# A change to a kernel

A Trainium2 kernel in Tile. Each change is traced through the code before it is run; then its result is given, and at the end why.

## The reference

~~~python
import numpy as np
import jax
import jax.numpy as jnp
def _softmax(x, axis=-1):
    return jax.nn.softmax(x, axis=axis)
def _gelu(x):
    return jax.nn.gelu(x, approximate=True)
def _silu(x):
    return jax.nn.silu(x)
def _sigmoid(x):
    return jax.nn.sigmoid(x)
def _layernorm(x, axis=-1, eps=1e-05):
    m = jnp.mean(x, axis=axis, keepdims=True)
    v = jnp.var(x, axis=axis, keepdims=True)
    return (x - m) / jnp.sqrt(v + eps)
def _scatter_add(tgt, idx, src, axis=0):
    return tgt.at[idx].add(src)
def _segment_sum(src, seg, n):
    return jax.ops.segment_sum(src, seg, n)
kernel_name = 'mk_adaln_ffn_d1_seqx_r4_4a0a41'
def setup_inputs(seed: int=0):
    np.random.seed(seed)
    _w = jnp.asarray
    def _rec_inputs():
        import jax
        import jax.numpy as jnp
        _rk = jax.random.key(seed)
        x = -7.109e-05 + 0.9999 * jax.random.normal(jax.random.fold_in(_rk, 1), (2, 1024, 256), jnp.float32)
        _lenS = 1024 - jax.random.randint(jax.random.fold_in(_rk, 7), (2,), 0, max(1, 1024 // 4) + 1, jnp.int32)
        _lenS2 = 1024 - jax.random.randint(jax.random.fold_in(_rk, 8), (2,), 0, max(1, 1024 // 4) + 1, jnp.int32)
        cond_1024 = 0.00191187 + 0.999416 * jax.random.normal(jax.random.fold_in(_rk, 11), (2, 256), jnp.float32)
        return (x, cond_1024)
    x, cond_1024 = _rec_inputs()
    def _L0_cond_setup():
        import jax, jax.numpy as jnp
        import numpy as np
        N, T, D, H = (64, 64, 256, 256)
        key = jax.random.key(seed)
        k1, k2, k3, k4 = jax.random.split(key, 4)
        x = jax.random.normal(k1, (N, T, D), dtype=jnp.float32)
        h0 = jax.random.normal(k2, (N, H), dtype=jnp.float32)
        Wx = jax.random.normal(k3, (D, H), dtype=jnp.float32) / jnp.sqrt(jnp.float32(D))
        Wh = jax.random.normal(k4, (H, H), dtype=jnp.float32) / jnp.sqrt(jnp.float32(H))
        b = jnp.zeros((H,), dtype=jnp.float32)
        return {'x': x, 'h0': h0, 'Wx': Wx, 'Wh': Wh, 'b': b}
    _L0_cond_all = _L0_cond_setup()
    _L0_cond_in = {k: v for k, v in _L0_cond_all.items() if k in ('Wx', 'Wh', 'b')}
    del _L0_cond_all
    def _L0_ffn_setup():
        import jax, jax.numpy as jnp
        import numpy as np
        B, S, H = (2, 512, 256)
        E, I, K = (8, 1024, 2)
        def _moe_forward(x, gate_w, wg, wu, wd):
            b, s, h = x.shape
            x_flat = x.reshape(-1, h)
            logits = x_flat @ gate_w.T
            top_v, top_i = jax.lax.top_k(logits, K)
            probs = jax.nn.softmax(top_v.astype(jnp.float32), axis=-1).astype(logits.dtype)
            one_hot = jax.nn.one_hot(top_i, E, dtype=probs.dtype)
            combine = jnp.einsum('tk,tke->et', probs, one_hot)
            def body(acc, ws):
                wge, wue, wde, we = ws
                hidden = jax.nn.silu(x_flat @ wge.T) * (x_flat @ wue.T)
                return (acc + we[:, None] * (hidden @ wde.T), None)
            out, _ = jax.lax.scan(body, jnp.zeros_like(x_flat), (wg, wu, wd, combine))
            return out.reshape(b, s, h)
        key = jax.random.key(seed)
        ks = jax.random.split(key, 5)
        scale_h = 1.0 / np.sqrt(H)
        scale_i = 1.0 / np.sqrt(I)
        x = jax.random.normal(ks[0], (B, S, H), dtype=jnp.float32)
        gate_w = jax.random.normal(ks[1], (E, H), dtype=jnp.float32) * scale_h
        wg = jax.random.normal(ks[2], (E, I, H), dtype=jnp.float32) * scale_h
        wu = jax.random.normal(ks[3], (E, I, H), dtype=jnp.float32) * scale_h
        wd = jax.random.normal(ks[4], (E, H, I), dtype=jnp.float32) * scale_i
        return {'x': x, 'gate_w': gate_w, 'wg': wg, 'wu': wu, 'wd': wd}
    _L0_ffn_all = _L0_ffn_setup()
    _L0_ffn_in = {k: v for k, v in _L0_ffn_all.items() if k in ('gate_w', 'wg', 'wu', 'wd')}
    del _L0_ffn_all
    return {'x': x, 'cond_1024': cond_1024, 'L0_cond_Wx': _L0_cond_in['Wx'], 'L0_cond_Wh': _L0_cond_in['Wh'], 'L0_cond_b': _L0_cond_in['b'], 'L0_ffn_gate_w': _L0_ffn_in['gate_w'], 'L0_ffn_wg': _L0_ffn_in['wg'], 'L0_ffn_wu': _L0_ffn_in['wu'], 'L0_ffn_wd': _L0_ffn_in['wd']}
def reference(x, cond_1024, L0_cond_Wx, L0_cond_Wh, L0_cond_b, L0_ffn_gate_w, L0_ffn_wg, L0_ffn_wu, L0_ffn_wd):
    import jax
    import jax.numpy as jnp
    def _L0_cond_ref(x, h0, Wx, Wh, b):
        import jax, jax.numpy as jnp
        import numpy as np
        N, T, D, H = (64, 64, 256, 256)
        xW = jnp.einsum('ntd,dh->nth', x, Wx) + b
        def step(prev_h, xw_t):
            next_h = jnp.tanh(xw_t + prev_h @ Wh)
            return (next_h, next_h)
        _, hs = jax.lax.scan(step, h0, jnp.swapaxes(xW, 0, 1))
        return jnp.swapaxes(hs, 0, 1)
    def _L0_ffn_ref(x, gate_w, wg, wu, wd):
        import jax, jax.numpy as jnp
        import numpy as np
        B, S, H = (2, 512, 256)
        E, I, K = (8, 1024, 2)
        def _moe_forward(x, gate_w, wg, wu, wd):
            b, s, h = x.shape
            x_flat = x.reshape(-1, h)
            logits = x_flat @ gate_w.T
            top_v, top_i = jax.lax.top_k(logits, K)
            probs = jax.nn.softmax(top_v.astype(jnp.float32), axis=-1).astype(logits.dtype)
            one_hot = jax.nn.one_hot(top_i, E, dtype=probs.dtype)
            combine = jnp.einsum('tk,tke->et', probs, one_hot)
            def body(acc, ws):
                wge, wue, wde, we = ws
                hidden = jax.nn.silu(x_flat @ wge.T) * (x_flat @ wue.T)
                return (acc + we[:, None] * (hidden @ wde.T), None)
            out, _ = jax.lax.scan(body, jnp.zeros_like(x_flat), (wg, wu, wd, combine))
            return out.reshape(b, s, h)
        return _moe_forward(x, gate_w, wg, wu, wd)
    x = x + _L0_ffn_ref(_L0_cond_ref(x, cond_1024, L0_cond_Wx, L0_cond_Wh, L0_cond_b), L0_ffn_gate_w, L0_ffn_wg, L0_ffn_wu, L0_ffn_wd)
    return x
_drawn_inputs = setup_inputs
def setup_inputs(seed=0):
    import zlib
    import numpy as np
    out = dict(_drawn_inputs(seed))
    spreads = {'L0_cond_b': (0.0, 0.1)}
    factors = {}
    for name, (base, spread) in spreads.items():
        noise = np.random.default_rng([zlib.crc32(name.encode()), seed]).standard_normal(out[name].shape)
        drawn = base * np.exp(spread * noise) if base else spread * noise
        out[name] = jnp.asarray(drawn.astype(out[name].dtype))
    for name, factor in factors.items():
        out[name] = (out[name] * factor).astype(out[name].dtype)
    return out
~~~

## The kernel

This version passes the check below.

~~~python
from contextlib import ExitStack
import concourse.bass as bass
import concourse.tile as tile
from concourse import mybir
from concourse.bass import ds
from concourse._compat import with_exitstack
F32 = mybir.dt.float32
F32R = mybir.dt.float32r
F16 = mybir.dt.float16
I32 = mybir.dt.int32
U32 = mybir.dt.uint32
AF = mybir.ActivationFunctionType
ALU = mybir.AluOpType
AX = mybir.AxisListType
PSUM = bass.MemoryType.PSUM
DRAM = bass.MemoryType.DRAM
P = 128
D = 256
NT = 2048
L = 16
R = 16
E = 8
FF = 1024
NIC = FF // P
SPE = NT // P
MT = 4
KO = 3
ROW = D + E
S0 = 8
S16 = 28
GRP = 4
NA = 8
ET = 2
PIECES = (4, 6, 8, 10, 12, 14)
TOL = 2.0**-18
SLOW = (0, 2)
class InOrder:
    def __init__(self, tc, engine):
        self.tc, self.engine = tc, engine
    def __getattr__(self, name):
        f = getattr(self.engine, name)
        return lambda *a, **k: self.tc.keep_in_program_order(f(*a, **k))
@with_exitstack
def rnn_moe(ctx, tc, xT, xrows, h0T, Wx, Wh, b, gw, W, out):
    nc = tc.nc
    pe = tc.keep_in_program_order
    vec, act, pool = (InOrder(tc, e) for e in (nc.vector, nc.scalar, nc.gpsimd))
    cst = ctx.enter_context(tc.tile_pool(name="cst", bufs=1))
    dram = ctx.enter_context(tc.tile_pool(name="dram", bufs=1, space=DRAM))
    ov = ctx.enter_context(tc.tile_pool(name="ov", bufs=1))
    wctx = ctx.enter_context(ExitStack())
    rows_d = dram.tile([NT, ROW], F32, name="rows_d")
    rows_e = dram.tile([NA * P, ROW], F32, name="rows_e")
    ig = cst.tile([P, 2, P + E], F32, name="ig")
    ident = cst.tile([P, P], F32, name="ident")
    iota_i = cst.tile([P, P], I32, name="iota_i")
    iota_f = cst.tile([P, P], F32, name="iota_f")
    part_i = cst.tile([P, R], I32, name="part_i")
    tokp1 = cst.tile([P, R], F32, name="tokp1")
    iota_m = cst.tile([P, P, 2 * GRP], F16, name="iota_m")
    tok16 = cst.tile([P, R, 2], F16, name="tok16")
    trash = cst.tile([P, E * SPE // MT, MT], F32, name="trash").rearrange("p a b -> p (a b)")
    trash_i = cst.tile([P, E * SPE // MT, MT], I32, name="trash_i")
    upper = cst.tile([P, P], F16, name="upper")
    ones16 = cst.tile([P, P], F16, name="ones16")
    base = cst.tile([P, E], F16, name="base")
    last = cst.tile([P, E, SPE - MT], F32, name="last")
    nc.gpsimd.iota(iota_i, pattern=[[1, P]], base=0, channel_multiplier=0)
    nc.gpsimd.iota(part_i, pattern=[[P, R]], base=1, channel_multiplier=1)
    nc.gpsimd.iota(trash_i, pattern=[[0, E * SPE // MT], [P, MT]], base=NT + 1, channel_multiplier=1)
    def constants(part):
        if part == 0:
            vec.tensor_copy(iota_f, iota_i)
            vec.tensor_copy(tokp1, part_i)
            vec.tensor_scalar(ident, iota_f, 1.0, tokp1[:, 0:1], ALU.add, ALU.is_equal)
        elif part == 1:
            vec.tensor_scalar(upper, iota_f, 1.0, tokp1[:, 0:1], ALU.add, ALU.is_gt)
            vec.tensor_copy(ig[:, 0, 0:P], ident)
            vec.tensor_copy(ig[:, 1, E : P + E], ident)
            vec.tensor_copy(iota_m, iota_f.unsqueeze(2).to_broadcast([P, P, 2 * GRP]))
        elif part == 2:
            vec.tensor_copy(tok16, tokp1.unsqueeze(2).to_broadcast([P, R, 2]))
            vec.tensor_copy(trash, trash_i.rearrange("p a b -> p (a b)"))
            vec.memset(ones16, 1.0)
            vec.tensor_scalar(base, iota_f[:, 0:E], float(SPE), None, ALU.mult)
        else:
            v = last.rearrange("p e t -> p (e t)")
            vec.tensor_scalar(v, iota_f[:, 0 : E * (SPE - MT)], float(P), float(MT * P), ALU.mult, ALU.add)
            vec.scalar_tensor_tensor(last, iota_f[:, 0:E].unsqueeze(2).to_broadcast([P, E, SPE - MT]), float(MT * P), last, ALU.mult, ALU.add)
    wpool = wctx.enter_context(tc.tile_pool(name="wpool", bufs=2))
    rawp = wctx.enter_context(tc.tile_pool(name="rawp", bufs=3))
    hidp = wctx.enter_context(tc.tile_pool(name="hidp", bufs=4))
    gp = wctx.enter_context(tc.tile_pool(name="gp", bufs=13))
    rt = wctx.enter_context(tc.tile_pool(name="rt", bufs=2))
    pgu = wctx.enter_context(tc.tile_pool(name="pgu", bufs=4, space=PSUM))
    ptp = wctx.enter_context(tc.tile_pool(name="ptp", bufs=2, space=PSUM))
    py = wctx.enter_context(tc.tile_pool(name="py", bufs=1, space=PSUM))
    def pgu_tile():
        return pgu.tile([P, 512], F32, name="pgu_t", tag="pgu")
    def ptr_tile():
        return ptp.tile([P, 512], F32, name="ptr", tag="ptr")
    def y_tile(i):
        return py.tile([P, 512], F32, name=f"yb{i}")
    def raw_tile():
        return rawp.tile([P, 2048], F32, name="raw", tag="raw")
    def split_tiles():
        t = {}
        for nm in ("gu_g", "gu_u"):
            t[nm] = [wpool.tile([P, 2, FF], F32R, name=f"{nm}{i}", tag=f"{nm}{i}") for i in range(2)]
        t["d"] = [wpool.tile([P, NIC, D], F32R, name=f"wd{i}", tag=f"wd{i}") for i in range(2)]
        return t
    def flat(t):
        return t.rearrange("p a c -> p (a c)")
    NAMES = ("gu_g", "gu_u", "d")
    def split_piece(t, raws, n, eng):
        c, o = n // 2, n % 2 * 1024
        hi, lo = (flat(v)[:, o : o + 1024] for v in t[NAMES[c]])
        raw = raws[c][:, o : o + 1024]
        pe(nc.scalar.copy(hi, raw))
        pe(eng.tensor_tensor(lo, raw, hi.bitcast(F32), ALU.subtract))
    inv = cst.tile([P, P], F32, name="inv")
    gidx = cst.tile([P, P], I32, name="gidx")
    sidx = cst.tile([P, P], I32, name="sidx")
    flags = cst.tile([P, 4], F32, name="flags")
    flags_i = cst.tile([P, 4], I32, name="flags_i")
    inv_e = cst.tile([P, ET], F32, name="inv_e")
    def gather_index(gi, v):
        vec.tensor_scalar(gi, v, -1.0, 0.0, ALU.add, ALU.max)
    def scatter_index(si, v, e_):
        vec.scalar_tensor_tensor(e_, v, 0.0, trash[:, 0 : v.shape[1]], ALU.is_equal, ALU.mult)
        vec.scalar_tensor_tensor(si, v, -1.0, e_, ALU.add, ALU.add)
    early = split_tiles()
    hall = [flat(t).bitcast(F32).rearrange("p (r c) -> p r c", r=R) for t in early["gu_g"]]
    xs = [flat(t).bitcast(F32) for t in early["gu_u"]]
    spare = [flat(t) for t in early["d"]]
    w_first = split_tiles()
    xp = wctx.enter_context(tc.tile_pool(name="xp", bufs=2))
    def token_parts(pool, n):
        return [pool.tile([P, 2, n * P], F32R, name=f"{nm}{n}") for nm in ("xhi", "xlo")]
    def transpose_tokens(x, tiles, which, ks, pt=None, engines=(nc.scalar, nc.vector)):
        n = len(ks) * len(which) * P
        pt = ptr_tile()[:, 0:n] if pt is None else pt[:, 0:n]
        pt = pt.rearrange("p (k i c) -> p k i c", k=len(ks), i=len(which))
        for m, k in enumerate(ks):
            for j, i in enumerate(which):
                pe(nc.tensor.transpose(pt[:, m, j, :], tiles[i][:, k * (P + E) : k * (P + E) + P], ident))
        c = slice(which[0] * P, (which[-1] + 1) * P)
        kk = slice(ks[0], ks[-1] + 1)
        pf = pt.rearrange("p k i c -> p k (i c)")
        hi, lo = (t[:, kk, c] for t in x)
        engines[0].copy(hi, pf)
        engines[1].tensor_tensor(lo, pf, hi.bitcast(F32), ALU.subtract)
    c1 = wctx.enter_context(ExitStack())
    rp = c1.enter_context(tc.tile_pool(name="rp", bufs=1))
    hp = c1.enter_context(tc.tile_pool(name="hp", bufs=3))
    rows2 = ov.tile([P, GRP * ROW], F32, name="rows2")
    wx = rp.tile([P, 2, D], F32, name="wx")
    wh = rp.tile([P, 2, D], F32, name="wh")
    bs = rp.tile([P, 2], F32, name="bs")
    h0 = rp.tile([P, 2, 2], F32, name="h0")
    zl = cst.tile([P, P], F32, name="zl")
    warm = rt.tile([P, 1], F32, name="warm")
    vec.memset(zl, 0.0)
    def load_x(eng, a, c):
        for k in range(2):
            eng.dma_start(xs[k][:, a:c], xT[k * P : (k + 1) * P, a:c])
    nc.sync.dma_start(wx, Wx.rearrange("(k p) h -> p k h", p=P))
    load_x(act, 1024, 1280)
    nc.sync.dma_start(bs, b.rearrange("(j p) -> p j", p=P))
    act.activation(warm, zl[:, 0:1], AF.Tanh)
    for c in range(4):
        constants(c)
    load_x(nc.sync, 1280, 1536)
    nc.sync.dma_start(h0, h0T.rearrange("(k p) b -> p k b", p=P))
    nc.sync.dma_start(wh, Wh.rearrange("(k p) h -> p k h", p=P))
    for a, c in ((1536, 2048), (0, 512), (512, 1024)):
        load_x(nc.sync, a, c)
    gwv = gw.rearrange("(k p) e -> p k e", p=P)
    nc.sync.dma_start(ig[:, 0, P : P + E], gwv[:, 0, :])
    nc.sync.dma_start(ig[:, 1, 0:E], gwv[:, 1, :])
    def start_output():
        nc.sync.dma_start(out[0:NT, :], xrows)
        nc.sync.dma_start(out[NT : NT + MT * P, :], xrows[0 : MT * P, :])
    wh16 = rp.tile([P, 2, D], F16, name="wh16")
    wxs = [rp.tile([P, 2, D], F32R, name=f"wx{i}") for i in range(2)]
    xparts = [
        [spare[0][:, o + i * 512 : o + (i + 1) * 512].rearrange("p (k t) -> p k t", k=2) for i in range(2)]
        for o in (0, 1024)
    ]
    xw = [
        hidp.tile([P, 512], F32R, name=nm, tag=nm).bitcast(F32).rearrange("p (j i t) -> p j i t", j=2, i=2)
        for nm in ("hh", "hl")
        for _ in range(4)
    ]
    acc = [[pgu_tile()[:, 0:P] for j in range(2)] for a in range(2)]
    pos_ps = y_tile(0)[:, 0 : (GRP + 1) * E].rearrange("p (i e) -> p i e", e=E)
    inv_ps = y_tile(1)[:, 0:P]
    def fl(t):
        return t.rearrange("p b q -> p (b q)")
    def bq(t):
        return t.rearrange("p (b q) -> p b q", b=2)
    for _ in range(2):
        for a in range(2):
            for j in range(2):
                pe(nc.tensor.matmul(acc[a][j], lhsT=zl, rhs=zl, start=True, stop=True, skip_group_check=True))
    order = [(S0 // 2 + m) % (R // 2) for m in range(R // 2)]
    def x_first(i):
        r = S0 + i
        pt = ptr_tile()[:, 0 : 2 * P].rearrange("p (j t) -> p j t", j=2)
        for j in range(2):
            for k in range(2):
                pe(nc.tensor.matmul(pt[:, j, :], lhsT=wx[:, k, j * P : (j + 1) * P], rhs=xs[k][:, r * P : (r + 1) * P], start=(k == 0), stop=(k == 1)))
        vec.tensor_tensor(xw[r // 2][:, :, i, :], pt, bs.unsqueeze(2).to_broadcast([P, 2, P]), ALU.add)
    def x_split(n, k, eng, low=pool):
        m = order[n]
        hi, lo = (t[:, k, :] for t in xparts[n % 2])
        x = xs[k][:, m * 2 * P : (m + 1) * 2 * P]
        (act.copy if eng is act else eng.tensor_copy)(hi, x)
        low.tensor_tensor(lo, x, hi.bitcast(F32), ALU.subtract)
    def x_product(n, j):
        m = order[n]
        pt = ptr_tile()[:, 0 : 2 * P]
        ops = [(wxs[a][:, k, j * P : (j + 1) * P], xparts[n % 2][c][:, k, :]) for k in range(2) for a, c in ((0, 0), (1, 0), (0, 1))]
        for i, (l, r) in enumerate(ops):
            pe(nc.tensor.matmul(pt, lhsT=l, rhs=r, start=(i == 0), stop=(i == len(ops) - 1)))
        return pt
    def x_store(n, j, pt):
        vec.tensor_scalar(xw[order[n]][:, j].rearrange("p i t -> p (i t)"), pt, bs[:, j : j + 1], None, ALU.add)
    def seed(s, fresh=None):
        sh = 3 - s // L
        r = s % L
        for j in range(2):
            to = bq(acc[s % 2][j])[:, :, sh:64]
            if j == 1 and fresh is not None:
                vec.tensor_scalar(to, bq(fresh[:, r % 2 * P : (r % 2 + 1) * P])[:, :, 0 : 64 - sh], bs[:, j : j + 1], None, ALU.add)
            else:
                copy = act.copy if j == 1 and s >= 50 else vec.tensor_copy
                copy(to, bq(xw[r // 2][:, j, r % 2, :])[:, :, 0 : 64 - sh])
    early_tiles, late_tiles = [], []
    NV = SPE - MT
    valid = ov.tile([P, E, NV], F32, name="valid")
    eq = ov.tile([P, P - ET], F32, name="eq")
    sel = ov.tile([P, R, E], F16, name="sel")
    hot_space = spare[1].bitcast(F16)
    groups = []
    for g in range(R // GRP):
        o = (g % 2) * 4 * GRP * P
        gr = {"r0": g * GRP, "n": GRP}
        space = rows2 if g == 2 else xs[g % 3 % 2][:, 0 : GRP * ROW]
        gr["rows"] = space.rearrange("p (i c) -> p i c", c=ROW)
        gr["am"], gr["bv"] = (hot_space[:, o + c * 2 * GRP * P : o + (c + 1) * 2 * GRP * P].rearrange("p (m i) -> p m i", m=P) for c in range(2))
        groups.append(gr)
    def route_tile(gr, r):
        i = r - gr["r0"]
        if i == 0:
            gr["mx"] = rt.tile([P, gr["n"], 8], F32, name="mx")
            gr["mi"] = rt.tile([P, gr["n"], 8], U32, name="mi")
        pt = ptr_tile()[:, 0:ROW]
        for k in range(2):
            pe(nc.tensor.matmul(pt[:, k * P : (k + 1) * P + E], lhsT=hall[k][:, r, :], rhs=ig[:, k, :], start=(k == 0), stop=(k == 1), skip_group_check=True))
        act.copy(gr["rows"][:, i, :], pt)
    def route_max(gr, r):
        i = r - gr["r0"]
        lg = gr["rows"][:, i, P : P + E]
        vec.max(gr["mx"][:, i, :], lg)
        vec.max_index(gr["mi"][:, i, :], gr["mx"][:, i, :], lg)
    def route_choice(gr):
        n = gr["n"]
        gr["oh"] = oh = rt.tile([P, n, 2, E], F32, name="oh")
        vec.tensor_tensor(
            oh,
            iota_f[:, 0:E].unsqueeze(1).unsqueeze(1).to_broadcast([P, n, 2, E]),
            gr["mi"][:, :, 0:2].unsqueeze(3).to_broadcast([P, n, 2, E]),
            ALU.is_equal,
        )
        vec.tensor_tensor(sel[:, gr["r0"] : gr["r0"] + n, :], oh[:, :, 0, :], oh[:, :, 1, :], ALU.add)
        gr["dl"] = dl = rt.tile([P, n], F32, name="dl")
        vec.tensor_tensor(dl, gr["mx"][:, :, 1], gr["mx"][:, :, 0], ALU.subtract)
    def rows_out(gr, cs):
        a, b = gr["r0"] * P, (gr["r0"] + gr["n"]) * P
        to = rows_e if b <= NA * P else rows_d
        for o, e in cs:
            nc.sync.dma_start(to[a:b, o:e].rearrange("(i p) c -> p i c", p=P), gr["rows"][:, :, o:e])
    def early_rows(g, eng):
        a, b = g * GRP * P, (g + 1) * GRP * P
        eng.dma_start(rows_d[a:b, :], rows_e[a:b, :])
    def route_exp(gr):
        gr["ex"] = rt.tile([P, gr["n"]], F32, name="ex")
        act.activation(gr["ex"], gr["dl"], AF.Exp)
    def route_position(gr):
        n, r0 = gr["n"], gr["r0"]
        w = n + 1
        ops = [(ones16, base.unsqueeze(1).to_broadcast([P, w, E]), pos_ps), (upper, sel[:, r0 : r0 + n, :], pos_ps[:, 0:n, :])]
        for r in range(r0 + n):
            m = max(0, r - r0 + 1)
            ops.append((ones16, sel[:, r : r + 1, :].to_broadcast([P, w - m, E]), pos_ps[:, m:w, :]))
        for m, (l, x, o) in enumerate(ops):
            pe(nc.tensor.matmul(
                o.rearrange("p i e -> p (i e)"), lhsT=l, rhs=x,
                start=(m == 0), stop=(m == len(ops) - 1), skip_group_check=True))
    def route_code(gr):
        n = gr["n"]
        rows = route_rows(gr)
        tmp = rt.tile([P, n, 2, E], F32, name="tmp")
        next(rows)
        vec.tensor_tensor(tmp, gr["oh"], pos_ps[:, 0:n, :].unsqueeze(2).to_broadcast([P, n, 2, E]), ALU.mult)
        code = rt.tile([P, n, 2], F32, name="code")
        next(rows)
        vec.tensor_reduce(code, tmp, AX.X, ALU.add)
        next(rows)
        big = 1.5 * 2.0**23 * P
        vv = rt.tile([P, n, 2], F32, name="vv")
        vec.tensor_scalar(vv, code, 0.5 - P / 2, big, ALU.add, ALU.add)
        gr["v16"] = v16 = rt.tile([P, n, 2], F16, name="v16")
        vec.tensor_scalar(v16, vv, -big, 1.0 / P, ALU.add, ALU.mult)
        gr["m16"] = m16 = rt.tile([P, n, 2], F16, name="m16")
        vec.scalar_tensor_tensor(m16, v16, -float(P), code, ALU.mult, ALU.add)
        if gr["r0"] + n == NA:
            vec.tensor_scalar(gap, pos_ps[:, n, 0:1], -1.0 / P, float(ET), ALU.mult, ALU.add)
            vec.tensor_scalar(base[:, 0:1], gap, 0.0, None, ALU.max)
    gap = ov.tile([P, 1], F32, name="gap")
    def route_onehot(gr, part):
        n, r0 = gr["n"], gr["r0"]
        sh = [P, P, 2 * n]
        def row(t):
            return t.rearrange("p i c -> p (i c)").unsqueeze(1).to_broadcast(sh)
        if part == 0:
            vec.tensor_tensor(gr["bv"], iota_m[:, :, 0 : 2 * n], row(gr["v16"]), ALU.is_equal)
        elif part == 1:
            eng = pool if gr["slow"] else vec
            eng.tensor_tensor(gr["bv"], gr["bv"], row(tok16[:, r0 : r0 + n, :]), ALU.mult)
        else:
            vec.tensor_tensor(gr["am"], iota_m[:, :, 0 : 2 * n], row(gr["m16"]), ALU.is_equal)
    def route_slots(gr, i):
        for c in range(2):
            first = gr["r0"] + i == 0 and c == 0
            last = gr["r0"] + i == R - 1 and c == 1
            pe(nc.tensor.matmul(inv_ps, lhsT=gr["am"][:, :, 2 * i + c], rhs=gr["bv"][:, :, 2 * i + c], start=first, stop=last, skip_group_check=True))
    def route_rows(gr):
        n, ex = gr["n"], gr["ex"]
        sm = rt.tile([P, n], F32, name="sm")
        vec.tensor_scalar(sm, ex, 1.0, None, ALU.add)
        yield
        pr = rt.tile([P, n, 2], F32, name="pr")
        vec.reciprocal(pr[:, :, 0], sm)
        yield
        vec.tensor_tensor(pr[:, :, 1], ex, pr[:, :, 0], ALU.mult)
        ohp = rt.tile([P, n, 2, E], F32, name="ohp")
        pool.tensor_tensor(ohp, gr["oh"], pr.unsqueeze(3).to_broadcast([P, n, 2, E]), ALU.mult)
        pool.tensor_tensor(gr["rows"][:, :, P : P + E], ohp[:, :, 0, :], ohp[:, :, 1, :], ALU.add)
        yield
    def gather(idx, rows=rows_d):
        xg = gp.tile([P, ROW], F32, name="xg")
        nc.gpsimd.indirect_dma_start(
            out=xg, out_offset=None, in_=rows[:, :],
            in_offset=bass.IndirectOffsetOnAxis(ap=idx, axis=0),
        )
        return xg
    def scatter(idx, y):
        return nc.gpsimd.indirect_dma_start(
            out=out[:, :], out_offset=bass.IndirectOffsetOnAxis(ap=idx, axis=0),
            in_=y, in_offset=None, compute_op=ALU.add,
        )
    def early_slots():
        vec.tensor_copy(inv_e, inv_ps[:, 0:ET])
        gather_index(gidx[:, 0:ET], inv_e)
        eq_e = rt.tile([P, ET], F32, name="eq_e")
        scatter_index(sidx[:, 0:ET], inv_e, eq_e)
        early_tiles.extend(gather(gidx[:, i : i + 1], rows_e) for i in range(ET))
    x4 = token_parts(xp, MT)
    def early_turn(i):
        transpose_tokens(x4, early_tiles, [i], [0, 1], pgu_tile(), (act, vec))
    def all_slots():
        gather_index(gidx[:, ET:P], inv_ps[:, ET:P])
        vec.tensor_copy(inv, inv_ps)
        late_tiles.extend(gather(gidx[:, i : i + 1]) for i in range(ET, MT))
        vec.tensor_tensor(valid, pos_ps[:, GRP, :].unsqueeze(2).to_broadcast([P, E, NV]), last, ALU.is_gt)
        scatter_index(sidx[:, ET:P], inv[:, ET:P], eq)
    first_raws = [{}, {}]
    def first_load(e, c):
        first_raws[e][c] = raw_tile()
        nc.sync.dma_start(first_raws[e][c], W[e][:, c * 2048 : (c + 1) * 2048])
    def first_weights(c, o):
        hi, lo = (flat(v) for v in w_first[NAMES[c]])
        raw = first_raws[0][c]
        cc = slice(o, o + 512)
        if c == 0:
            pool.tensor_copy(hi[:, cc], raw[:, cc])
        else:
            act.copy(hi[:, cc], raw[:, cc])
        (pool if c == 0 else vec).tensor_tensor(lo[:, cc], raw[:, cc], hi[:, cc].bitcast(F32), ALU.subtract)
    todo = {}
    def at(step, f, *args):
        todo.setdefault(step, []).append(lambda: f(*args))
    def run(step):
        for t in sorted(t for t in todo if t <= step):
            for f in todo.pop(t):
                f()
    for c in range(3):
        at(16 + c, first_load, 0, c)
        at(36 + 4 * c, first_load, 1, c)
        for o in range(4):
            at((22, 29, 37)[c] + 2 * o, first_weights, c, 512 * o)
    at(28, start_output)
    for g, gr in enumerate(groups):
        gr["slow"] = g in SLOW
        t0 = 48 + gr["r0"] + gr["n"]
        for r in range(gr["r0"], gr["r0"] + gr["n"]):
            at(r + 49, route_tile, gr, r)
            at(min(r + 50, 64), route_max, gr, r)
        if g == R // GRP - 1:
            at(64, route_choice, gr)
            at(64.1, route_exp, gr)
            at(64.1, act.activation, warm, zl[:, 0:1], AF.Silu)
            at(64, rows_out, gr, ((0, P), (P + E, ROW)))
            at(64.12, route_position, gr)
            at(64.12, route_code, gr)
            at(64.12, rows_out, gr, ((P, P + E),))
            at(64.15, route_onehot, gr, 0)
            at(64.15, route_onehot, gr, 1)
            at(64.3, route_onehot, gr, 2)
            for i in range(gr["n"]):
                at(66.6, route_slots, gr, i)
            continue
        at(t0 + 1, route_choice, gr)
        at(t0 + 1.5, route_exp, gr)
        at(t0 + 2, route_position, gr)
        at(t0 + 2, route_code, gr)
        at(t0 + 1.5, rows_out, gr, ((0, P), (P + E, ROW)))
        at(t0 + 2, rows_out, gr, ((P, P + E),))
        at(t0 + (3, 3, 4.05)[g], route_onehot, gr, 0)
        at(t0 + (3, 3, 4.05)[g], route_onehot, gr, 1)
        at((t0 + 4, t0 + 3, t0 + 4.15)[g], route_onehot, gr, 2)
        for i in range(gr["n"]):
            at(t0 + (5.5, 4.9, 6.6)[g], route_slots, gr, i)
    at(60.95, early_slots)
    at(63.9, early_turn, 0)
    at(64, early_turn, 1)
    at(56, early_rows, 0, nc.sync)
    at(64.9, early_rows, 1, act)
    at(66.6, all_slots)
    inj = {}
    for s, q in ((15, 2), (31, 1), (47, 0)):
        t = rp.tile([P, 2, 2, 64], F16 if s + 1 < S16 else F32, name=f"inj{s}")
        inj[s] = (t, q)
        if q:
            nc.gpsimd.memset(t[:, :, :, 0:q], 0.0)
        for k in range(2):
            nc.gpsimd.tensor_copy(t[:, k, :, q], h0[:, k, :])
    vec.tensor_copy(flat(wxs[0]), flat(wx))
    vec.tensor_tensor(flat(wxs[1]), flat(wx), flat(wxs[0]).bitcast(F32), ALU.subtract)
    for k in range(2):
        x_split(1, k, act, (vec, pool)[k])
    x_first(0)
    vec.tensor_copy(wh16, wh)
    x_first(1)
    seed(S0 + 1)
    x_store(1, 0, x_product(1, 0))
    prev = None
    for s in range(S0, 64):
        if s > S0:
            blocks = [(0, 0), (1, 0), (0, 1), (1, 1)] if s % 2 == 0 else [(0, 0), (0, 1), (1, 0), (1, 1)]
            w = wh16 if s < S16 else wh
            for i, (j, k) in enumerate(blocks):
                if i == 2:
                    run(s - 0.5)
                pe(nc.tensor.matmul(acc[s % 2][j], lhsT=w[:, k, j * P : (j + 1) * P], rhs=prev[k], start=False, stop=True, skip_group_check=True))
        n, late = (s - S0 + 3) // 2, None
        if n < R // 2:
            pt = x_product(n, (s - S0 + 3) % 2)
            if s % 2 == 0:
                late = n, 1, pt
            else:
                x_store(n, 0, pt)
        elif s < S16:
            pt = ptr_tile()[:, 0:P]
            for _ in range(2):
                pe(nc.tensor.matmul(pt, lhsT=zl, rhs=zl, start=True, stop=True))
        q0 = 0
        if s in inj:
            t, q = inj[s]
            q0 = q + 1
            dst = [t[:, k] for k in range(2)]
        elif s >= 48:
            dst = [bq(hall[k][:, s - 48, :]) for k in range(2)]
        else:
            half = s + 1 < S16
            t = hp.tile([P, 2, 2, 64], F16 if half else F32, name="h16" if half else "h32")
            dst = [t[:, k] for k in range(2)]
        if s == S0:
            q0 = 3 - s // L
            pool.memset(t[:, :, :, 0:q0], 0.0)
        for j in range(2):
            x = bq(xw[s // 2][:, j, s % 2, :])[:, :, 0 : 64 - q0] if s == S0 else bq(acc[s % 2][j])[:, :, q0:64]
            act.activation(dst[j][:, :, q0:64], x, AF.Tanh)
        prev = [fl(d) for d in dst]
        if s + 2 < 64:
            seed(s + 2, late and late[2])
        if late:
            x_store(*late)
        if s == S0:
            for k in range(2):
                x_split(2, k, act)
        n = (s - S0 + 6) // 2
        if n < R // 2:
            x_split(n, (s - S0) % 2, act)
        run(s)
    df = ov.tile([P, 2, 2, 63], F32, name="df")
    for k in range(2):
        vec.tensor_tensor(df[:, k], inj[47][0][:, k, :, 1:64], bq(hall[k][:, L - 1, :])[:, :, 0:63], ALU.subtract)
    c1.close()
    rank = ov.tile([P, E, NV], F32, name="rank")
    one = ov.tile([P, E, NV], F32, name="one")
    okm = ov.tile([P, 1], F32, name="okm")
    okh = ov.tile([P, 1], F16, name="okh")
    def starts_flag(ps):
        pe(nc.tensor.matmul(ps, lhsT=ones16, rhs=okh, start=True, stop=True))
        vec.tensor_scalar(flags[:, 0:1], ps, P - 0.5, None, ALU.is_lt)
    def starts_check():
        vec.tensor_tensor(df, df, df, ALU.mult)
        vec.tensor_scalar(df, df, TOL * TOL, None, ALU.is_le)
        vec.tensor_reduce(okm, df, AX.XYZ, ALU.min)
        vec.tensor_copy(okh, okm)
    def rank_tables():
        vec.memset(one, 1.0)
        vec.tensor_tensor_scan(flat(rank), flat(one), flat(valid), 0.0, ALU.mult, ALU.add)
        for c in range(2):
            vec.tensor_scalar(flags[:, 1 + c : 2 + c], rank[:, E - 1, NV - 1 : NV], -float(KO + c), 0.0, ALU.add, ALU.max)
        vec.tensor_tensor(flags[:, 3:4], flags[:, 0:1], flags[:, 1:2], ALU.add)
        vec.tensor_copy(flags_i, flags)
    def extra_tables(pool, kth, n):
        sh = [P, n, E, NV]
        bc = lambda t: t.unsqueeze(1).to_broadcast(sh)
        hit = pool.tile(sh, F32, name="hit")
        scr = pool.tile(sh, F32, name="scr")
        oinv = pool.tile([P, n], F32, name="oinv")
        oe = pool.tile([P, n], F32, name="oe")
        oeq = pool.tile([P, n], F32, name="oeq")
        oe_i = pool.tile([P, n], I32, name="oe_i")
        gi = pool.tile([P, n], I32, name="ogidx")
        si = pool.tile([P, n], I32, name="osidx")
        oh = pool.tile([P, n, E], F32, name="ooh")
        vec.tensor_tensor(hit, bc(rank), kth.unsqueeze(2).unsqueeze(2).to_broadcast(sh), ALU.is_equal)
        vec.tensor_tensor(hit, hit, bc(valid), ALU.mult)
        yield
        vec.tensor_tensor(scr, hit, bc(inv.rearrange("p (e j) -> p e j", e=E)[:, :, MT:SPE]), ALU.mult)
        vec.tensor_reduce(oinv, scr, AX.XY, ALU.add)
        yield
        vec.tensor_tensor(scr, hit, iota_f[:, 0:E].unsqueeze(1).unsqueeze(3).to_broadcast(sh), ALU.mult)
        vec.tensor_reduce(oe, scr, AX.XY, ALU.add)
        vec.tensor_copy(oe_i, oe)
        yield
        gather_index(gi, oinv)
        scatter_index(si, oinv, oeq)
        vec.tensor_tensor(oh, iota_f[:, 0:E].unsqueeze(1).to_broadcast([P, n, E]), oe.unsqueeze(2).to_broadcast([P, n, E]), ALU.is_equal)
        yield gi, si, oe_i, oh
    with ExitStack() as c2:
        yp = c2.enter_context(tc.tile_pool(name="yp", bufs=4))
        exp_ = c2.enter_context(tc.tile_pool(name="extra", bufs=2))
        def products(lhs_rhs, pt=None, terms=((0, 0), (1, 0), (0, 1)), first=True):
            if pt is None:
                pt = pgu_tile()
            for i, j in terms:
                for n, (a, b) in enumerate(lhs_rhs):
                    pe(nc.tensor.matmul(
                        pt, lhsT=a[i], rhs=b[j],
                        start=(first and i + j + n == 0), stop=(j == 1 and n == len(lhs_rhs) - 1), skip_group_check=True))
            return pt
        def gated(pg, pu):
            g = hidp.tile([P, 512], F32, name="g", bufs=2)[:, 0 : pg.shape[1]]
            nc.scalar.activation(g, pg, AF.Silu)
            nc.vector.tensor_tensor(g, g, pu, ALU.mult)
            return g
        def halves(src):
            n = src.shape[1]
            hh = hidp.tile([P, 512], F32R, name="hh")
            hl = hidp.tile([P, 512], F32R, name="hl") if n == 512 else hh[:, n : 2 * n]
            hh = hh[:, 0:n]
            nc.scalar.copy(hh, src)
            nc.vector.tensor_tensor(hl, src, hh.bitcast(F32), ALU.subtract)
            return hh, hl
        def pick(ts, k, c):
            return [t[:, k, c] for t in ts]
        class Unit:
            def __init__(u, e=None, t0=0, nt=MT, tiles=None, tab=None, k=0):
                u.main = e is not None
                u.tiles = [] if tiles is None else tiles
                u.e, u.tab, u.k = e, tab, k
                u.t0, u.nt = (t0, nt) if u.main else (0, 1)
                u.steps = NIC if u.main else 2
                u.hid, u.w, u.x, u.added = {}, None, None, []
                u.banks = lambda: [y_tile(i) for i in range(2 if u.nt == MT else 1)]
            def gather(u):
                if u.main:
                    sl = [slice(u.e * SPE + i, u.e * SPE + i + 1) for i in range(u.t0, u.t0 + u.nt)]
                    u.idx = [sidx[:, c] for c in sl]
                    if not u.tiles:
                        u.tiles.extend(gather(gidx[:, c]) for c in sl)
                    u.comb = [t[:, P + u.e : P + u.e + 1] for t in u.tiles]
                    return
                gi, si = u.tab[:2]
                u.idx = [si[:, u.k : u.k + 1]]
                u.tiles = [gather(gi[:, u.k : u.k + 1])]
            def load(u, c):
                if c == 0:
                    u.raws = {}
                    if u.main:
                        u.src = W[u.e]
                    else:
                        e = nc.values_load(u.tab[2][0:1, u.k : u.k + 1], engines=[mybir.EngineType.SP], min_val=0, max_val=E - 1)
                        u.src = W[ds(e, 1)].rearrange("a p c -> p (a c)")
                u.raws[c] = raw_tile()
                nc.sync.dma_start(u.raws[c], u.src[:, c * 2048 : (c + 1) * 2048])
            def piece(u, n, eng, after=None):
                if n == 0:
                    u.w = split_tiles()
                split_piece(u.w, u.raws, n, eng)
                if after is not None and n % 2 == 1:
                    after.load(n // 2)
            def turn(u):
                if u.x is None:
                    u.x = token_parts(xp if u.main else exp_, u.nt)
                if u.nt < MT:
                    for i in range(u.nt):
                        transpose_tokens(u.x, u.tiles, [i], [0, 1])
                else:
                    for k in range(2):
                        transpose_tokens(u.x, u.tiles, range(u.nt), [k])
                if not u.main:
                    t = exp_.tile([P, E], F32, name="cmt")
                    pe(nc.vector.tensor_tensor(t, u.tiles[0][:, P : P + E], u.tab[3][:, u.k, :], ALU.mult))
                    cm = exp_.tile([P, 1], F32, name="cm")
                    pe(nc.vector.tensor_reduce(cm, t, AX.X, ALU.add))
                    u.comb = [cm]
            def front(u, s, between=None):
                w, x = u.w, u.x
                if u.main:
                    c = slice(s * P, (s + 1) * P)
                    n = u.nt * P
                    pt = [None, None]
                    if n == 256:
                        t = pgu_tile()
                        pt = [t[:, 0:n], t[:, n : 2 * n]]
                    pairs = [[(pick(w[nm], k, c), pick(x, k, slice(0, n))) for k in range(2)] for nm in NAMES[:2]]
                    if between is None:
                        pg, pu = (products(ab, p) for ab, p in zip(pairs, pt))
                    else:
                        pg, pu = (products(ab, p, ((0, 0), (1, 0)), ab is pairs[0]) for ab, p in zip(pairs, pt))
                        between()
                        for ab, p in zip(pairs, (pg, pu)):
                            products(ab, p, ((0, 1),))
                else:
                    c = slice(s * 512, (s + 1) * 512)
                    a = slice(0, P)
                    pg, pu = (products([(pick(x, k, a), pick(w[nm], k, c)) for k in range(2)]) for nm in NAMES[:2])
                u.hid[s] = pg, pu
            def gate(u, s):
                u.hid[s] = gated(*u.hid[s])
                if u.main:
                    u.hid[s] = halves(u.hid[s])
            def middle(u, s):
                if not u.main:
                    pt = ptr_tile()
                    for i in range(4):
                        c = slice(i * P, (i + 1) * P)
                        pe(nc.tensor.transpose(pt[:, c], u.hid[s][:, c], ident))
                    u.hid[s] = halves(pt)
            def back(u, s, which=range(4)):
                if s == 0:
                    ys = [t.rearrange("p (m d) -> p m d", d=D) for t in u.banks()]
                    per = -(-u.nt // len(ys))
                    u.y = [(ys[i // per][:, i % per, :], i % per == 0) for i in range(u.nt)]
                h = u.hid[s]
                wd = u.w["d"]
                for i in range(u.nt if u.main else 4):
                    if i not in which:
                        continue
                    ic, m = (s, i) if u.main else (4 * s + i, 0)
                    yt, first = u.y[m]
                    for n, (a, b) in enumerate(((0, 0), (0, 1), (1, 0))):
                        pe(nc.tensor.matmul(
                            yt, lhsT=h[a][:, i * P : (i + 1) * P], rhs=wd[b][:, ic, :],
                            start=(ic == 0 and first and n == 0), stop=(ic == NIC - 1 and n == 2), skip_group_check=True))
                if s == u.steps - 1:
                    for i in range(u.nt):
                        if i not in which:
                            continue
                        y = yp.tile([P, D], F32, name="y")
                        nc.scalar.activation(y, u.y[i][0], AF.Copy, scale=u.comb[i])
                        ins = scatter(u.idx[i], y).ins
                        for o in u.added:
                            tc.declare_no_dep(ins, o, reason="a unit's tiles add to different rows")
                        u.added.append(ins)
        tables = extra_tables(ov, iota_f[:, 1 : KO + 2], KO + 1)
        units = [Unit(e=0, nt=ET, tiles=early_tiles), Unit(e=0, t0=ET, nt=MT - ET, tiles=late_tiles)]
        units[0].gather()
        units[0].banks = lambda: [pgu_tile()]
        units[0].w = units[1].w = w_first
        for i in range(2):
            units[i].x = [t[:, :, i * ET * P : (i + 1) * ET * P] for t in x4]
        for e in range(1, E):
            units.append(Unit(e=e))
            if E - 1 - KO <= e < E - 1:
                units.append(Unit(k=e - (E - 1 - KO)))
        units[2].raws = first_raws[1]
        units[-1].banks = lambda: [y_tile(0), ptr_tile(), y_tile(1), ptr_tile()]
        steps = [(i, s) for i, u in enumerate(units) for s in range(u.steps)]
        spare = Unit(k=KO)
        units.append(spare)
        done = []
        ahead = 2
        def piece(i, n, eng):
            units[i].piece(n, eng, units[i + 1] if i + 1 < len(units) else None)
        run(64)
        for n in range(len(steps)):
            i, s = steps[n]
            u = units[i]
            if n == 0:
                run(64.1)
            u.front(s, (lambda: run(64.12)) if n == 0 else None)
            run(64 + n + 0.15)
            u.gate(s)
            done.append((u, s))
            run(64 + n + 0.3)
            if n == 16:
                starts_check()
            elif n == 20:
                starts_flag(ptr_tile()[:, 0:1])
                rank_tables()
            elif 22 <= n < 26:
                tab = next(tables)
                for v in units:
                    v.tab = tab
            if n in PIECES:
                piece(2, PIECES.index(n), nc.vector)
            if s < 2 and i > 2:
                piece(i, 4 + s, nc.vector if u.main else nc.gpsimd)
            if i + 1 < len(units):
                if u.main and s == 2 and i > 0:
                    while ahead < len(units) and ahead <= i + 2 and (ahead == i + 1 or not units[i + 1].main):
                        units[ahead].gather()
                        ahead += 1
                if u.main and 2 <= s < 6 and i > 1:
                    piece(i + 1, s - 2, nc.vector)
                if not u.main:
                    piece(i + 1, 2 * s, nc.vector)
                    piece(i + 1, 2 * s + 1, nc.vector)
                if units[i + 1] is not spare and ((u.main and s == 6) or (not u.main and s == 0)):
                    if i == 0:
                        units[1].gather()
                    units[i + 1].turn()
            if 1 <= n <= len(steps):
                u, s = done[n - 1]
                u.middle(s)
            if 2 <= n < len(steps) - 2:
                u, s = done[n - 2]
                u.back(s)
            run(64 + n + 0.6)
        s = NIC - 4
        for i, which in ((s, range(4)), (s + 1, (0,)), (s + 2, (0,)), (s + 1, (1,)), (s + 3, (0,)), (s + 2, (1,)), (s + 3, (1,))):
            u.back(i, which)
        for t in (2, 3):
            for i in range(s + 1, NIC):
                u.back(i, (t,))
        spare.piece(4, nc.vector)
        spare.piece(5, nc.vector)
        def alone(u):
            u.turn()
            for s in range(2):
                u.front(s)
                u.gate(s)
            for s in range(2):
                u.middle(s)
                u.back(s)
        kc = ov.tile([P, 1], F32, name="kc")
        nc.vector.memset(kc, float(KO + 1))
        more = nc.values_load(flags_i[0:1, 1:2], min_val=0, max_val=E * NV)
        with tc.If(more > 0):
            alone(spare)
            rest = nc.values_load(flags_i[0:1, 2:3], min_val=0, max_val=E * NV)
            with tc.For_i(0, rest, 1):
                nc.vector.tensor_scalar(kc, kc, 1.0, None, ALU.add)
                *_, tab = extra_tables(exp_, kc, 1)
                u = Unit(tab=tab)
                u.gather()
                for c in range(3):
                    u.load(c)
                for n in range(6):
                    u.piece(n, nc.vector)
                alone(u)
    wctx.close()
    redo = nc.values_load(flags_i[0:1, 0:1], min_val=0, max_val=1)
    with tc.If(redo > 0):
        stepwise(tc, xT, xrows, h0T, Wx, Wh, b, W, out, ig, iota_f)
@with_exitstack
def stepwise(ctx, tc, xT, xrows, h0T, Wx, Wh, b, W, out, ig, iota_f):
    nc = tc.nc
    fp = ctx.enter_context(tc.tile_pool(name="fp", bufs=1))
    fw = ctx.enter_context(tc.tile_pool(name="fw", bufs=2))
    pa = ctx.enter_context(tc.tile_pool(name="pa", bufs=2, space=PSUM))
    xs = fp.tile([P, 2, NT], F32, name="fxs")
    wx = fp.tile([P, 2, D], F32, name="fwx")
    wh = fp.tile([P, 2, D], F32, name="fwh")
    bs = fp.tile([P, 2], F32, name="fbs")
    xw = fp.tile([P, 2, R, 2, 64], F32, name="fxw")
    hall = fp.tile([P, 2, R, 2, 64], F32, name="fhall")
    hs = fp.tile([P, 2, R, 2], F32, name="fhs")
    yacc = fp.tile([P, R, D], F32, name="fyacc")
    nc.sync.dma_start(xs, xT.rearrange("(k p) t -> p k t", p=P))
    nc.sync.dma_start(wx, Wx.rearrange("(k p) h -> p k h", p=P))
    nc.sync.dma_start(wh, Wh.rearrange("(k p) h -> p k h", p=P))
    nc.sync.dma_start(bs, b.rearrange("(j p) -> p j", p=P))
    nc.sync.dma_start(hs[:, :, R - 1, :], h0T.rearrange("(k p) b -> p k b", p=P))
    nc.sync.dma_start(yacc, xrows.rearrange("(r p) d -> p r d", p=P))
    for j in range(2):
        for g in range(4):
            pt = pa.tile([P, 512], F32, name="fpt")
            for k in range(2):
                nc.tensor.matmul(pt, lhsT=wx[:, k, j * P : (j + 1) * P], rhs=xs[:, k, g * 512 : (g + 1) * 512], start=(k == 0), stop=(k == 1))
            nc.vector.tensor_scalar(xw[:, j, 4 * g : 4 * g + 4].rearrange("p r b q -> p (r b q)"), pt, bs[:, j : j + 1], None, ALU.add)
    with tc.For_i(0, 64, 1) as q:
        xq = fw.tile([P, 2, R, 2], F32, name="fxq")
        nc.vector.tensor_copy(xq, xw[:, :, :, :, ds(q, 1)].rearrange("p j r b o -> p j r (b o)"))
        for r in range(R):
            pt = pa.tile([P, 2, 2], F32, name="fph")
            for j in range(2):
                for k in range(2):
                    nc.tensor.matmul(pt[:, j, :], lhsT=wh[:, k, j * P : (j + 1) * P], rhs=hs[:, k, (r - 1) % R, :], start=(k == 0), stop=(k == 1))
            pre = fw.tile([P, 2, 2], F32, name="fpre")
            nc.vector.tensor_tensor(pre, pt, xq[:, :, r, :], ALU.add)
            nc.scalar.activation(hs[:, :, r, :], pre, AF.Tanh)
        nc.vector.tensor_copy(hall[:, :, :, :, ds(q, 1)].rearrange("p j r b o -> p j r (b o)"), hs)
    hv = hall.rearrange("p k r b q -> p k (r b q)")
    comb = fp.tile([P, R, E], F32, name="fcomb")
    for r in range(R):
        lg = fw.tile([P, E], F32, name="flg")
        pt = pa.tile([P, E], F32, name="fpl")
        for k in range(2):
            nc.tensor.matmul(pt, lhsT=hv[:, k, r * P : (r + 1) * P], rhs=ig[:, k, (1 - k) * P : (1 - k) * P + E], start=(k == 0), stop=(k == 1))
        nc.vector.tensor_copy(lg, pt)
        mx = fw.tile([P, 8], F32, name="fmx")
        mi = fw.tile([P, 8], U32, name="fmi")
        mif = fw.tile([P, 2], F32, name="fmif")
        nc.vector.max(mx, lg)
        nc.vector.max_index(mi, mx, lg)
        nc.vector.tensor_copy(mif, mi[:, 0:2])
        pr = fw.tile([P, 4], F32, name="fpr")
        nc.vector.tensor_tensor(pr[:, 2:3], mx[:, 1:2], mx[:, 0:1], ALU.subtract)
        nc.scalar.activation(pr[:, 3:4], pr[:, 2:3], AF.Exp)
        nc.vector.tensor_scalar(pr[:, 2:3], pr[:, 3:4], 1.0, None, ALU.add)
        nc.vector.reciprocal(pr[:, 0:1], pr[:, 2:3])
        nc.vector.tensor_tensor(pr[:, 1:2], pr[:, 3:4], pr[:, 0:1], ALU.mult)
        oh = fw.tile([P, 2, E], F32, name="foh")
        for c in range(2):
            nc.vector.tensor_scalar(oh[:, c, :], iota_f[:, 0:E], mif[:, c : c + 1], pr[:, c : c + 1], ALU.is_equal, ALU.mult)
        nc.vector.tensor_tensor(comb[:, r, :], oh[:, 0, :], oh[:, 1, :], ALU.add)
    ec = fp.tile([P, 1], F32, name="fec")
    nc.vector.memset(ec, -1.0)
    with tc.For_i(0, E, 1) as e:
        w = fp.tile([P, 3 * NT], F32, name="fw_e")
        nc.sync.dma_start(w, W[ds(e, 1)].rearrange("a p c -> p (a c)"))
        nc.vector.tensor_scalar(ec, ec, 1.0, None, ALU.add)
        ohe = fw.tile([P, E], F32, name="fohe")
        nc.vector.tensor_scalar(ohe, iota_f[:, 0:E], ec, None, ALU.is_equal)
        cw = fw.tile([P, R, E], F32, name="fcw")
        nc.vector.tensor_tensor(cw, comb, ohe.unsqueeze(1).to_broadcast([P, R, E]), ALU.mult)
        ce = fw.tile([P, R], F32, name="fce")
        nc.vector.tensor_reduce(ce, cw, AX.X, ALU.add)
        for g in range(4):
            hid = fw.tile([P, NIC, 512], F32, name="fhid")
            for ic in range(NIC):
                gu = []
                for m in range(2):
                    pt = pa.tile([P, 512], F32, name="fpt")
                    for k in range(2):
                        o = m * 2 * FF + k * FF + ic * P
                        nc.tensor.matmul(pt, lhsT=w[:, o : o + P], rhs=hv[:, k, g * 512 : (g + 1) * 512], start=(k == 0), stop=(k == 1))
                    gu.append(pt)
                nc.scalar.activation(hid[:, ic, :], gu[0], AF.Silu)
                nc.vector.tensor_tensor(hid[:, ic, :], hid[:, ic, :], gu[1], ALU.mult)
            for i in range(4):
                r = 4 * g + i
                pt = pa.tile([P, D], F32, name="fpy")
                for ic in range(NIC):
                    o = 4 * FF + ic * D
                    nc.tensor.matmul(pt, lhsT=hid[:, ic, i * P : (i + 1) * P], rhs=w[:, o : o + D], start=(ic == 0), stop=(ic == NIC - 1))
                nc.vector.scalar_tensor_tensor(yacc[:, r, :], pt, ce[:, r : r + 1], yacc[:, r, :], ALU.mult, ALU.add)
    nc.sync.dma_start(out[0:NT, :].rearrange("(r p) d -> p r d", p=P), yacc)
_INS = ["xT", "xrows", "h0T", "Wx", "Wh", "b", "gw", "W"]
def kernel(x, cond_1024, L0_cond_Wx, L0_cond_Wh, L0_cond_b, L0_ffn_gate_w, L0_ffn_wg, L0_ffn_wu, L0_ffn_wd):
    import numpy as _np
    import concourse.bacc as _bacc
    import concourse.tile as _tile
    from concourse import mybir as _mybir
    from concourse.bass_utils import run_bass_kernel_spmd as _run
    x = _np.asarray(x)
    xr = x.reshape(2, 64, L, D)
    up = lambda w: _np.asarray(w).reshape(E, FF, 2, P).transpose(0, 3, 2, 1).reshape(E, P, 2 * FF)
    dn = _np.asarray(L0_ffn_wd).reshape(E, D, NIC, P).transpose(0, 3, 2, 1).reshape(E, P, NIC * D)
    ins = {
        "xT": xr.transpose(3, 2, 0, 1).reshape(D, NT),
        "xrows": xr.transpose(2, 0, 1, 3).reshape(NT, D),
        "h0T": _np.asarray(cond_1024).T,
        "Wx": L0_cond_Wx,
        "Wh": L0_cond_Wh,
        "b": L0_cond_b,
        "gw": _np.asarray(L0_ffn_gate_w).T,
        "W": _np.concatenate([up(L0_ffn_wg), up(L0_ffn_wu), dn], axis=2),
    }
    nc = _bacc.Bacc("TRN2", target_bir_lowering=False, num_devices=1)
    arrays, args = {}, []
    for name in _INS:
        a = _np.ascontiguousarray(ins[name])
        arrays[f"in_{name}_dram"] = a
        args.append(nc.dram_tensor(f"in_{name}_dram", a.shape, _mybir.dt.from_np(a.dtype), kind="ExternalInput").ap())
    out = nc.dram_tensor("out_0_dram", (NT + MT * P, D), _mybir.dt.float32, kind="ExternalOutput").ap()
    with _tile.TileContext(nc) as tc:
        rnn_moe(tc, *args, out)
    r = _run(nc, [arrays], core_ids=[0])
    got = r.results[0]["out_0_dram"][:NT]
    return _np.ascontiguousarray(got.reshape(L, 2, 64, D).transpose(1, 2, 0, 3).reshape(2, 1024, D))
~~~

## The check

Each version is built for the chip and then run in the instruction-level simulator with its race detector on. The run must end, and the outputs must be finite and agree with the reference within bounds. A version can fail by a data race, a semaphore race, a deadlock, NaN or inf, wrong values, a read of memory that it has not written, or a refusal by the build. The simulator fills memory that was never written with NaN and refuses most reads of bytes that still belong to an earlier tile. Tile gives a tile its slot at its first write; tiles of one tag take their slots in the order in which the code first writes them, while other ready work may be reordered; a deadlock over slots is found when the kernel is built. The race detector takes semaphore waits and drains, with what follows from them, as order. Queue order serves between TensorE's matmuls and transposes, except in the row-tile case below; on another engine it does not order a compute instruction's write after an earlier compute instruction's read, whatever the distance. It also counts as data races, when nothing orders them, two engines on one PSUM bank and 32-partition quadrant, reads included; two matmuls from different row tiles of one tiling mode into one bank and quadrant; and two Pool instructions in which different Q7 cores both read or both write the same 16 partitions, the cores being counted from each operand's start partition. A wait on an engine's compute instruction covers its earlier compute instructions. Most reads of SBUF or PSUM bytes last written under another tensor's name are refused, padding included.

## Change 1, to the kernel above

~~~diff
--- before.py
+++ after.py
@@ -424,8 +424,8 @@
             continue
         at(t0 + 1, route_choice, gr)
         at(t0 + 1.5, route_exp, gr)
-        at(t0 + 2, route_position, gr)
-        at(t0 + 2, route_code, gr)
+        at(t0 + (2, 2, 2.5)[g], route_position, gr)
+        at(t0 + (2, 2, 2.5)[g], route_code, gr)
         at(t0 + 1.5, rows_out, gr, ((0, P), (P + E, ROW)))
         at(t0 + 2, rows_out, gr, ((P, P + E),))
         at(t0 + (3, 3, 4.05)[g], route_onehot, gr, 0)
~~~

### Trace

1. The diff has one hunk, in the scheduling loop over `groups`. `at(t0 + 2, route_position, gr)` and `at(t0 + 2, route_code, gr)` move to `t0 + (2, 2, 2.5)[g]`. Only the g=2 entry differs. Buffers behind these calls: `pos_ps` (y_tile(0)), `sel`, `base`, rt tags `sm`, `pr`, `ohp`, `tmp`, `code`, `vv`, `v16`, `m16`, and `gr["rows"]`. The neighbouring `rows_out` lines are unaltered.

2. Step numbers by hand. `t0 = 48 + gr["r0"] + gr["n"]`: g=0 has r0=0 and t0=52, g=1 has r0=4 and t0=56, g=2 has r0=8 and t0=60. For g=3 the branch ends in `continue`, so the tuple is indexed only with 0, 1, 2 and is never out of range. For g=0 and g=1 the steps stay 54 and 58. For g=2 position and code move from 62 to 62.5.

3. When does 62.5 run? `run(step)` pops every key `t <= step` in sorted order. In the loop, `run(s)` closes iteration s=62, and `run(s - 0.5)` at `i == 2` of s=63 is `run(62.5)`. The moved calls are therefore emitted inside the products of s=63, after everything keyed 62.

4. Do the later consumers still come after? `route_onehot` part 0 and 1 for g=2 are at 64.05, part 2 at 64.15, and slots at 66.6. They need `gr["v16"]` and `gr["m16"]`, set at 62.5, so the keys exist. Closed.

5. Does `pos_ps` or `sel` change meaning in between? Group 3 writes its slice of `sel` in `route_choice` at 64 and rewrites `pos_ps` at 64.12. Group 2's position uses `for r in range(r0 + n)`, that is r=0..11, and `sel` for r=8..11 is written at 61. `base[:, 0:1]` is changed by group 1's code at 58. The same values reach group 2, so its slot codes are unchanged.

6. Slots of the pool `rt` with bufs=2: group 2's `oh` and `ex` come from 61 and 61.5, and group 3's from 64 and 64.1. Group 2's last reads of `oh` at 62.5 precede group 3's first write in program order, so no cycle of waits arises.

7. Which data does `rows_out` read? The unaltered line is `at(t0 + 2, rows_out, gr, ((P, P + E),))`, key 62 for g=2. Columns P to P+E of `gr["rows"]` first receive the logits, through `act.copy(gr["rows"][:, i, :], pt)` in `route_tile` at steps 57 to 60. They are then overwritten with routing weights in `route_rows`: `pool.tensor_tensor(gr["rows"][:, :, P : P + E], ohp[:, :, 0, :], ohp[:, :, 1, :], ALU.add)`. `route_rows` is driven only by `route_code`.

8. Is the weight write before or after the DMA now? At key 62 only the DMA is emitted, and the Pool write follows at 62.5. Program order is now read, then write. Tile tracks that pair as write-after-read, so the Pool add waits for the DMA: no data race, but the DMA carries the raw logits. For g=0 and g=1 `route_code` still precedes `rows_out` at the same key by insertion order.

9. Is there a second copy that would repair it? For g=2, a=1024 and b=1536, which exceeds `NA * P` = 1024, so `to` is `rows_d`. `early_rows` copies only groups 0 and 1, and g=3 writes rows 1536 to 2047. Nothing rewrites rows 1024 to 1535 of `rows_d`.

10. Do the wrong columns reach the output? `gather` reads `rows_d`. `u.comb = [t[:, P + u.e : P + u.e + 1] for t in u.tiles]` takes the column of the unit's expert, and `nc.scalar.activation(y, u.y[i][0], AF.Copy, scale=u.comb[i])` scales the product before the scatter add. Overflow units multiply the same columns by the one-hot `ooh`. All 512 tokens of group 2 are thus weighted by two logits where softmax probabilities belong.

11. Size of the error: `gate_w` has scale 1/16 over 256 tanh values, so the logits have a spread of several tenths. The two largest of eight are near 0.9 and 0.5, against probabilities near 0.6 and 0.4, and they need not sum to 1. That is an error of tens of percent in the FFN term for a quarter of the tokens. The values are written logits, finite, so neither NaN nor an unwritten read follows.

12. Does the `starts_check` fallback hide it? `stepwise` runs only if the chunked starts differ by more than `TOL`; the change does not touch that flag.

13. Weighing: slots, PSUM order and dependencies close in steps 4 to 8. The stale DMA in steps 7 to 10 is certain on every schedule, since the dependency order itself fixes it. The forecast is a run that ends with finite, wrong outputs for tokens 1024 to 1535.

Verdict before the run: it gives wrong values (chance of passing: 3 in 100).

### Result

The version gave wrong values.

~~~text
output 0 (2, 1024, 256): relative error 9.312e-02 (under 2e-2 is asked for); farthest at (0, 890, 147): -3.327694892883301 for -0.9597930908203125
~~~

## Trying a fix

Steps 7 to 10 found it. The farthest point (0, 890, 147) fits: token 890 = 55 * 16 + 10, so r = 10, inside group 2, row 1335 of `rows_d`. The repair must emit `rows_out` of columns P to P+E after `route_code`, at 62.5 for g=2.

~~~diff
--- before.py
+++ after.py
@@ -428,5 +428,5 @@
         at(t0 + (2, 2, 2.5)[g], route_code, gr)
         at(t0 + 1.5, rows_out, gr, ((0, P), (P + E, ROW)))
-        at(t0 + 2, rows_out, gr, ((P, P + E),))
+        at(t0 + (2, 2, 2.5)[g], rows_out, gr, ((P, P + E),))
         at(t0 + (3, 3, 4.05)[g], route_onehot, gr, 0)
         at(t0 + (3, 3, 4.05)[g], route_onehot, gr, 1)
~~~

At key 62.5 the list now holds position, code and then the DMA, so Tile sees the Pool add as the write that the DMA reads, and row 1335 carries probabilities. The DMA is still issued before the gathers at 66.6. Groups 0 and 1 keep their keys. No tile, slot or byte is added. The remaining risk is a fault of the moved position and code calls inside the products of s=63, hidden by the wrong values; their PSUM banks are separate, so it weighs little. Chance of passing: 94 in 100.

The patched version passed the check.

The pass confirms that the weight columns of group 2 have to be sent after `route_code`. This cures the fault: position and code keep their move to 62.5, and only the transfer of group 2's weight columns follows them, at the same key. The patched version was not run on a chip. Calling `rows_out` at the end of `route_code` would serve as well.

## Why change 1 failed

The deciding rule comes from the code: a transfer sends what was written before it in program order, and tracked dependencies keep that order instead of choosing the intended one. Before the change both calls shared key 62. `todo` keeps a key's calls in insertion order, and `route_code` is inserted before this `rows_out`. A chip would be harmed too, because the program itself orders the read first.

The trace in hindsight. The forecast was right. Step 8 decided it, noting that at key 62 "only the DMA is emitted" and the Pool write comes later; steps 9 and 10 carry the logits to the output.

Step 13 is false in "finite, wrong outputs for tokens 1024 to 1535". Those are kernel rows of `rows_d`. After the final transpose they are the positions whose index modulo 16 is 8 to 11, in both batches: 4*64*2 = 512 tokens.

Step 11's "near 0.9 and 0.5" is an estimate that no printed number tests. The failing run ended with finite values, so step 11 held on NaN. Step 6 on slots held as well: the patched version keeps the moved calls at 62.5 and passed.

To carry over. When a scheduled step that overwrites a buffer in place is moved later, check each transfer that must send the new contents: if it is now called before the moved step, by a lower key or by an earlier place in the list of the same key, tracked dependencies will order it first and send the old contents.
